# A change to a kernel

A Trainium2 kernel in Tile for eight cores. Each change is traced through the code before it is run; then its result is given, and at the end why.

## The inputs

From the reference program:

~~~python
kernel_name = 'mk_prb_d1_jaxref_r4_49d362'
~~~

The reference program's inputs, by name, type and shape, before any split over the cores:

~~~text
L0_attn_x: bfloat16 [4, 512, 512]
L0_attn_Win: bfloat16 [2048, 512]
L0_attn_Wconv: bfloat16 [1024, 1, 4]
L0_attn_bconv: bfloat16 [1024]
L0_attn_Wx: bfloat16 [160, 1024]
L0_attn_Wdt: bfloat16 [1024, 128]
L0_attn_bdt: bfloat16 [1024]
L0_attn_Wout: bfloat16 [512, 1024]
L0_attn_A_log: bfloat16 [1024, 16]
L0_attn_D: bfloat16 [1024]
L0_ffn_w_gating: bfloat16 [2, 512, 2048]
L0_ffn_w_linear: bfloat16 [2048, 512]
~~~

## The kernel

This version passes the check below.

~~~python
import concourse.bass as bass
import concourse.tile as tile
from concourse import mybir
from concourse.libnrt import PhysicalAddress, get_dma_mask_from_physical, logical_to_physical_core_id
from concourse.masks import make_identity
BF = mybir.dt.bfloat16
F16 = mybir.dt.float16
F32 = mybir.dt.float32
I16 = mybir.dt.int16
AF = mybir.ActivationFunctionType
ALU = mybir.AluOpType
POOL = mybir.EngineType.Pool
ORDERED = {mybir.EngineType.PE, mybir.EngineType.Activation, mybir.EngineType.DVE, POOL}
GROUPS = [list(range(8))]
L = 512
H = 512
NT = 4
ND = 4
N = 16
R = 128
NK = 8
TS = 384
EPS = 1e-5
S8 = 2.0 ** -8
RC = 1.5 * 2.0 ** 30
XC = 512 + 128
def input_shard_spec():
    b = ("core_a", "core_b")
    return {
        "L0_attn_x": (b, None, None),
        "L0_attn_Wconv": ("hbm", None, None),
        "L0_attn_bconv": ("hbm",),
        "L0_attn_Wx": (None, "hbm"),
        "L0_attn_Wdt": ("hbm", None),
        "L0_attn_bdt": ("hbm",),
        "L0_attn_Wout": (None, "hbm"),
        "L0_attn_A_log": ("hbm", None),
        "L0_attn_D": ("hbm",),
        "L0_ffn_w_gating": (None, None, "hbm"),
        "L0_ffn_w_linear": ("hbm", None),
    }
def _send(arm, cc, dst, src, peer_rank, sem):
    lg = arm.logical
    pp = logical_to_physical_core_id(lg - lg % 8 + peer_rank, arm.node_id_4, trn_type="TRN2")
    pa = PhysicalAddress.from_phys(pp)
    mask = get_dma_mask_from_physical(arm.pa.phys, pp)
    cc.remote_dma(dst, src, remote_sem=sem, pid=pa.pnc, routing_id=arm.pa.rid, dma_engine_mask=mask)
    return bin(mask).count("1")
def kernel(tc: tile.TileContext, ins: dict, outs: list) -> None:
    nc = tc.nc
    x_d, Win_d = ins["L0_attn_x"], ins["L0_attn_Win"]
    out_d = outs[0]
    half = nc.sync.partition_id() % 2
    with (
        tc.sbuf_pool(name="sb", bufs=1) as sb,
        tc.sbuf_pool(name="wk", bufs=2) as wk,
        tc.tile_pool(name="dr", bufs=1, space=bass.MemoryType.DRAM) as dr,
        tc.psum_pool(name="ps", bufs=2) as ps,
        tc.manual_schedule(engines=ORDERED),
    ):
        V, S, P, T = nc.vector, nc.scalar, nc.gpsimd, nc.tensor
        x = sb.tile([128, NT, H], BF, name="x")
        for h in range(2):
            nc.sync.dma_start(out=x[:, 2 * h:2 * h + 2], in_=x_d[0, 256 * h:256 * h + 256].rearrange("(t p) h -> p t h", p=128))
        win = sb.tile([128, 8, H], BF, name="win", tag="s1")
        nc.sync.dma_start(out=win[:, 0:4, :], in_=Win_d[bass.ds(half * 512, 512), :].rearrange("(t p) h -> p t h", p=128))
        wx = sb.tile([128, H], BF, name="wx")
        wx2 = sb.tile([32, H], BF, name="wx2")
        wcv = sb.tile([128, ND, 4], BF, name="wcv")
        smal = sb.tile([128, 3, ND], BF, name="smal")
        alog = sb.tile([128, ND, N], BF, name="alog")
        S.dma_start(out=wcv[:], in_=ins["L0_attn_Wconv"][:, :, :].rearrange("(t p) o k -> p t (o k)", p=128))
        for i, k in ((0, "L0_attn_bconv"), (1, "L0_attn_bdt"), (2, "L0_attn_D")):
            S.dma_start(out=smal[:, i, :], in_=ins[k][:].rearrange("(t p) -> p t", p=128))
        S.dma_start(out=wx[:], in_=ins["L0_attn_Wx"][0:128, :])
        S.dma_start(out=wx2[:], in_=ins["L0_attn_Wx"][128:160, :])
        S.dma_start(out=alog[:], in_=ins["L0_attn_A_log"][:, :].rearrange("(t p) n -> p t n", p=128))
        nc.sync.dma_start(out=win[:, 4:8, :], in_=Win_d[bass.ds(half * 512 + 1024, 512), :].rearrange("(t p) h -> p t h", p=128))
        wdt = sb.tile([128, ND, R], BF, name="wdt")
        nc.sync.dma_start(out=wdt[:], in_=ins["L0_attn_Wdt"][:, :].rearrange("(t p) r -> p t r", p=128))
        wg = sb.tile([128, 2, 4, 1024], BF, name="wg", tag="big")
        for g in range(2):
            nc.sync.dma_start(out=wg[:, g], in_=ins["L0_ffn_w_gating"][g].rearrange("(k p) f -> p k f", p=128))
        wl = sb.tile([128, NK, H], BF, name="wl")
        nc.sync.dma_start(out=wl[:], in_=ins["L0_ffn_w_linear"][:, :].rearrange("(k p) f -> p k f", p=128))
        wo = sb.tile([128, 4, H], BF, name="wo")
        nc.sync.dma_start(out=wo[:], in_=ins["L0_attn_Wout"][:, :].rearrange("(k p) f -> p k f", p=128))
        wz = sb.tile([128, 512], BF, name="wz", tag="s10")
        V.memset(wz[:], 0.0)
        idb = sb.tile([128, 128], BF, name="idb")
        make_identity(nc, idb[:])
        hsp = sb.tile([128, ND, L + 4], BF, name="hsp", tag="s5")
        P.memset(hsp[:, :, 0:4], 0.0)
        xp = sb.tile([128, XC], BF, name="xp")
        xr = sb.tile([128, XC], BF, name="xr")
        wcf = sb.tile([128, ND, 4], F32, name="wcf")
        sm = sb.tile([128, 3, ND], F32, name="sm")
        dgc = sb.tile([128, ND, 4, 128], BF, name="dgc", tag="s6")
        dgD = sb.tile([128, ND, 128], BF, name="dgD")
        NDA = 7
        dAs = [sb.tile([128, 2 * L], F32, name=f"dA{i}") for i in range(NDA)]
        for t_ in dAs:
            P.memset(t_[:, 0:L + 1:L], 0.0)
        warm = sb.tile([128, 1], F32, name="warm")
        P.memset(warm[:], 1.0)
        aneg = sb.tile([128, ND, N], F32, name="aneg")
        S.activation(warm[:], warm[:], AF.Sqrt)
        P.tensor_copy(wcf[:], wcv[:])
        P.tensor_copy(sm[:], smal[:])
        for d in (0, 2, 3):
            for k in range(4):
                P.tensor_scalar(dgc[:, d, k, :], idb[:], wcf[:, d, k:k + 1], None, ALU.mult)
        idh = sb.tile([128, 128], F16, name="idh")
        P.tensor_copy(idh[:], idb[:])
        idx = sb.tile([128, 128], BF, name="idx")
        P.tensor_scalar(idx[:], idb[:], 2.0 ** -17, None, ALU.mult)
        for d in range(ND):
            P.tensor_scalar(dgD[:, d, :], idb[:], sm[:, 2, d:d + 1], None, ALU.mult)
        def pst(tag, dt=F32, cols=L):
            return ps.tile([128, cols], dt, name=tag, tag=tag)
        def warmup(n):
            p = pst("mm")
            for _ in range(n):
                T.matmul(p[:], wz[:, 0:128], wz[:], start=True, stop=True)
        def transp(dst, srcs, ident, dt, eng, tag):
            p = pst(tag, dt)
            w = 0
            for s in srcs:
                rows = s.shape[0]
                T.transpose(p[:, w:w + rows], s, ident[:rows, :rows])
                w += rows
            src = p[:, :w]
            if len(dst.shape) == 3:
                src = src.rearrange("p (k t) -> p k t", k=dst.shape[1])
            if eng == "v":
                V.tensor_copy(dst, src)
            else:
                S.copy(dst, src)
        def qround(ap):
            v = ap.bitcast(I16)
            V.tensor_scalar(v, v, RC, RC, ALU.add, ALU.subtract)
        winT = sb.tile([128, 4, 1024], BF, name="winT")
        xnT = sb.tile([128, 4, L], BF, name="xnT", tag="s8")
        xqT = sb.tile([128, 4, L], F16, name="xqT", tag="s11")
        st = sb.tile([128, NT, 6], F32, name="st")
        mv = sb.tile([128, NT, 2], F32, name="mv")
        rs = sb.tile([128, NT], F32, name="rs")
        rs8 = sb.tile([128, NT], F32, name="rs8")
        xn = sb.tile([128, NT, H], BF, name="xn", tag="s3")
        xq = sb.tile([128, NT, H], F16, name="xq", tag="s4")
        wxT = sb.tile([128, ND, 160], BF, name="wxT")
        wdtT = sb.tile([128, 512], BF, name="wdtT")
        for h in (0, 1):
            hh = slice(2 * h, 2 * h + 2)
            for t in (2 * h, 2 * h + 1):
                V.bn_stats(st[:, t, :], x[:, t, :])
                V.bn_aggr(mv[:, t, :], st[:, t, :])
            V.tensor_scalar(rs[:, hh], mv[:, hh, 1], EPS, None, ALU.add)
            S.activation(rs[:, hh], rs[:, hh], AF.Sqrt)
        for t in range(NT):
            if t % 2 == 0:
                V.reciprocal(rs[:, t:t + 2], rs[:, t:t + 2])
            V.tensor_scalar(xn[:, t, :], x[:, t, :], mv[:, t, 0:1], rs[:, t:t + 1], ALU.subtract, ALU.mult)
        warmup(13)
        pwx = pst("mm", BF, 4 * 160)
        for d in range(ND):
            T.transpose(pwx[:, d * 160:d * 160 + 128], wx[:, d * 128:(d + 1) * 128], idb[:])
            T.transpose(pwx[:, d * 160 + 128:(d + 1) * 160], wx2[:, d * 128:(d + 1) * 128], idb[0:32, 0:32])
        S.copy(wxT[:].rearrange("p d c -> p (d c)"), pwx[:])
        pwi = ps.tile([128, 4, L], BF, name="db", tag="db")
        for k in range(4):
            for e in range(4):
                T.transpose(pwi[:, k, e * 128:(e + 1) * 128], win[:, e, k * 128:(k + 1) * 128], idb[:])
        for k in (0, 2):
            S.copy(winT[:, k:k + 2, 0:512], pwi[:, k:k + 2, :])
        pxn = ps.tile([128, 4, L], BF, name="db", tag="db")
        for t in range(NT):
            for k in range(4):
                T.transpose(pxn[:, k, t * 128:(t + 1) * 128], xn[:, t, k * 128:(k + 1) * 128], idb[:])
        warmup(4)
        for k in (0, 2):
            V.tensor_copy(xnT[:, k:k + 2, :], pxn[:, k:k + 2, :])
        S.activation(aneg[:], alog[:], AF.Exp)
        S.activation(warm[:], warm[:], AF.Silu)
        u = sb.tile([128, ND, L], BF, name="u")
        def hs(d, eng):
            p = pst("mm")
            for k in range(4):
                T.matmul(p[:], winT[:, k, d * 128:(d + 1) * 128], xnT[:, k, :], start=(k == 0), stop=(k == 3))
            if eng == "s":
                S.copy(hsp[:, d, 4:], p[:])
            else:
                V.tensor_copy(hsp[:, d, 4:], p[:])
        def conv(d):
            p = pst("y")
            for k in range(4):
                T.matmul(p[:], dgc[:, d, k, :], hsp[:, d, 1 + k:1 + k + L], start=(k == 0), stop=(k == 3))
            return p
        cva = sb.tile([128, L], F32, name="cva", tag="s7")
        def conv_ew(d, eng):
            a = cva[:]
            eng.tensor_scalar(a, hsp[:, d, 1:1 + L], wcf[:, d, 0:1], None, ALU.mult)
            for k in range(1, 4):
                eng.scalar_tensor_tensor(a, hsp[:, d, 1 + k:1 + k + L], wcf[:, d, k:k + 1], a, ALU.mult, ALU.add)
            return a
        def silu(d, p):
            S.activation(u[:, d, :], p, AF.Silu, bias=sm[:, 0, d:d + 1])
        wgq = wg[:].bitcast(F16)
        wlq = wl[:].bitcast(F16)
        def quant(eng, q, w):
            eng.tensor_scalar(q, w, S8, None, ALU.mult)
            v = w.bitcast(I16)
            eng.tensor_scalar(v, v, RC, RC, ALU.add, ALU.subtract)
        hs(1, "v")
        c1 = conv_ew(1, V)
        quant(V, wgq[:, 0], wg[:, 0])
        hs(0, "s")
        hs(2, "s")
        c0 = conv(0)
        silu(0, c0[:])
        hs(3, "s")
        c2 = conv(2)
        silu(2, c2[:])
        transp(wdtT[:], [wdt[:, d, :] for d in range(ND)], idb, BF, "v", "mm")
        c3 = conv(3)
        silu(1, c1)
        silu(3, c3[:])
        for k in range(2):
            transp(winT[:, k, 512:1024], [win[:, 4 + e, k * 128:(k + 1) * 128] for e in range(4)], idb, BF, "v", "mm")
        V.tensor_scalar(aneg[:], aneg[:], -1.0, None, ALU.mult)
        pa = ps.tile([128, 2, L], F32, name="db", tag="db")
        order = (0, 2, 1, 3)
        for d in order:
            T.matmul(pa[:, 0, :], wxT[:, d, 0:128], u[:, d, :], start=(d == 0), stop=(d == 3))
        for t in range(NT):
            for d in order:
                T.matmul(pa[:, 1, t * 32:(t + 1) * 32], u[:, d, t * 128:(t + 1) * 128], wxT[:, d, 128:160], start=(d == 0), stop=(d == 3))
        V.tensor_copy(xp[:, 0:512], pa[:, 0, :])
        V.tensor_copy(xp[:, 512:640], pa[:, 1, 0:128])
        for k in (2, 3):
            transp(winT[:, k, 512:1024], [win[:, 4 + e, k * 128:(k + 1) * 128] for e in range(4)], idb, BF, "s", "mm")
        V.tensor_scalar(rs8[:], rs[:], S8, None, ALU.mult)
        for t in range(NT):
            V.tensor_scalar(xq[:, t, :], x[:, t, :], mv[:, t, 0:1], rs8[:, t:t + 1], ALU.subtract, ALU.mult)
        qround(xq[:])
        with tc.collective(replica_groups=GROUPS, shared_outs=[xr[:]], sems=1, alternate_barrier_sems=True) as cc:
            for arm in tc.SwitchCoreId([POOL]):
                _send(arm, cc, xr[:], xp[:], (arm.logical % 8) ^ 1, cc.sems[0])
            cc.wait_inc(cc.sems[0], 16, acquire=[xr[:]], expected_ns=2000)
        sg = sb.tile([128, ND, L], BF, name="sg")
        def f_sg(d, act=False):
            p = pst("mm" if act else "y")
            for k in range(4):
                T.matmul(p[:], winT[:, k, 512 + d * 128:512 + (d + 1) * 128], xnT[:, k, :], start=(k == 0), stop=(k == 3))
            if act:
                S.activation(sg[:, d, :], p[:], AF.Silu)
            else:
                S.copy(sg[:, d, :], p[:])
        f_sg(0, True)
        f_sg(1, True)
        S.activation(warm[:], warm[:], AF.Softplus)
        dtin = sb.tile([128, L], BF, name="dtin", tag="s10")
        V.tensor_add(dtin[:], xp[:, 0:512], xr[:, 0:512])
        bt = sb.tile([128, NT, N], F32, name="bt")
        ctm = sb.tile([128, NT, N], BF, name="ctm")
        bc0 = xp[:, 512:640].rearrange("p (t n) -> p t n", t=NT)
        bc1 = xr[:, 512:640].rearrange("p (t n) -> p t n", t=NT)
        V.tensor_add(bt[:], bc0[:, :, 0:16], bc1[:, :, 0:16])
        V.tensor_add(ctm[:], bc0[:, :, 16:32], bc1[:, :, 16:32])
        ct = sb.tile([16, L], BF, name="ct")
        cdr = dr.tile([16, L], BF, name="cdr")
        cb = sb.tile([128, N, L], BF, name="cb")
        dg = sb.tile([128, NT, N, 128], BF, name="dg")
        for a, b in ((2, 4), (4, 8), (8, 16)):
            for t in range(NT):
                P.affine_select(dg[:, t, a:b, :], bt[:, t, a:b].unsqueeze(2).to_broadcast([128, b - a, 128]), [[0, b - a], [1, 128]],
                                ALU.is_equal, 0.0, base=0, channel_multiplier=-1)
        dt = sb.tile([128, ND, L], F32, name="dt", tag="s1")
        du = sb.tile([128, ND, L], BF, name="du")
        duT = sb.tile([128, NT, ND, 128], BF, name="duT")
        def dt_mm(d, tag):
            p = pst(tag)
            T.matmul(p[:], wdtT[:, d * 128:(d + 1) * 128], dtin[:], start=True, stop=True)
            return p
        def dt_act(d, p):
            S.activation(dt[:, d, :], p[:], AF.Softplus, bias=sm[:, 1, d:d + 1])
        def diag_b(n):
            for t in range(NT):
                V.tensor_scalar(dg[:, t, n, :], idb[:], bt[:, t, n:n + 1], None, ALU.mult)
        dt_act(0, dt_mm(0, "mm"))
        diag_b(0)
        diag_b(1)
        V.tensor_mul(du[:, 0, :], dt[:, 0, :], u[:, 0, :])
        pct = pst("mm", BF)
        for t in range(NT):
            T.transpose(pct[0:16, t * 128:(t + 1) * 128], ctm[:, t, :], idb[:])
        V.tensor_copy(ct[:], pct[0:16, :])
        nc.sync.dma_start(out=cdr[:], in_=ct[:])
        for n0 in range(0, N, 4):
            nc.sync.dma_start(out=cb[:, n0:n0 + 4, :], in_=cdr[n0:n0 + 4, :].unsqueeze(0).to_broadcast([128, 4, L]))
        gu = sb.tile([128, NK, L], F16, name="gu")
        up = sb.tile([128, NK, L], F16, name="up")
        woT = sb.tile([128, ND, H], BF, name="woT", tag="s6")
        ffo = sb.tile([128, NT, H], BF, name="ffo", tag="s4")
        yg = sb.tile([128, ND, L], BF, name="yg", tag="s5")
        part1 = sb.tile([128, 3 * H], BF, name="part1", tag="s3")
        part2 = sb.tile([128, H], BF, name="part2")
        zero = sb.tile([128, 8], F32, name="zero")
        P.memset(zero[:], 0.0)
        hl = sb.tile([128, 2, N], BF, name="hl")
        def f_in(g, j):
            p = pst("mm")
            for k in range(4):
                T.matmul(p[:], wgq[:, g, k, j * 128:(j + 1) * 128], xqT[:, k, :], start=(k == 0), stop=(k == 3))
            S.mul((gu, up)[g][:, j, :], p[:], 256.0)
        def f_xq(t):
            transp(xqT[:, :, t * 128:(t + 1) * 128], [xq[:, t, k * 128:(k + 1) * 128] for k in range(4)], idh, F16, "v", "mm")
        def f_gelu():
            S.activation(sg[:, 2:4], sg[:, 2:4], AF.Silu)
            for a in (0, 4):
                S.activation(gu[:, a:a + 4, :], gu[:, a:a + 4, :], AF.Gelu_apprx_tanh, scale=256.0)
        def f_act(a):
            V.tensor_mul(up[:, a:a + 4, :], up[:, a:a + 4, :], gu[:, a:a + 4, :])
            qround(up[:, a:a + 4, :])
        fd = {}
        def f_down(t, q):
            if q == 0:
                fd[t] = pst("mm")
                T.matmul(fd[t][:], idx[:], x[:, t, :], start=True, stop=False)
            for j in range(4 * q, 4 * q + 4):
                T.matmul(fd[t][:], up[:, j, t * 128:(t + 1) * 128], wlq[:, j, :], start=False, stop=(j == NK - 1))
            if q == 1:
                S.mul(ffo[:, t, :], fd[t][:], 65536.0)
        def f_wo(d):
            transp(woT[:, d, :], [wo[:, k, d * 128:(d + 1) * 128] for k in range(4)], idb, BF, "s", "mm")
        def g_du(d):
            P.tensor_mul(du[:, d, :], dt[:, d, :], u[:, d, :])
        def g_duT(d, eng="s"):
            transp(duT[:, :, d, :], [du[:, d, t * 128:(t + 1) * 128] for t in range(NT)], idb, BF, eng, "mm")
        items, groups = [], []
        for d in range(ND):
            for n0 in range(0, N, 2):
                items.append((d, list(range(n0, n0 + 2)), 0, L if d < 2 else TS, 0))
                if n0 % 4 == 0:
                    groups.append((d, list(range(n0, n0 + 4)), [len(items) - 1, len(items)]))
        for d in (2, 3):
            for ns in (range(0, 6), range(6, 11), range(11, 16)):
                items.append((d, list(ns), TS, L, 1))
                groups.append((d, list(ns), [len(items) - 1]))
        NI = len(items)
        gof = {i: g for g, (_, _, its) in enumerate(groups) for i in its}
        dbp, hhs, hcs, py, zeroed = {}, {}, {}, {}, {}
        def shape(i):
            d, ns, t0, t1, c = items[i]
            return d, ns, t0, t1, c, t1 - t0 + c
        def g_db(i):
            d, ns, t0, t1, c, w = shape(i)
            p = ps.tile([128, 1024], F32, name="db", tag="db")
            dbp[i] = p
            for j, n in enumerate(ns):
                for t in range(t0 // 128, t1 // 128):
                    a = j * w + c + t * 128 - t0
                    cuts = [a, 512, a + 128] if a < 512 < a + 128 else [a, a + 128]
                    for b, e in zip(cuts, cuts[1:]):
                        T.matmul(p[:, b:e], duT[:, t, d, :], dg[:, t, n, b - a:e - a], start=True, stop=True)
            if c:
                lo = sum(1 for j in range(len(ns)) if j * w < 512)
                for a, b in ((0, lo), (lo, len(ns))):
                    T.matmul(p[:, a * w:(b - 1) * w + 1:w], idb[:], hl[:, d - 2, ns[a]:ns[a] + b - a], start=True, stop=True)
        def g_exp(i):
            d, ns, t0, t1, c, w = shape(i)
            da = dAs[i % NDA]
            if zeroed.get(i % NDA, L) != w:
                S.copy(da[:, w:(len(ns) - 1) * w + 1:w], zero[:, 0:len(ns) - 1])
                zeroed[i % NDA] = w
            for j, n in enumerate(ns):
                S.activation(da[:, j * w + 1:(j + 1) * w], dt[:, d, t0 + 1 - c:t1], AF.Exp, scale=aneg[:, d, n:n + 1])
        def g_scan(i):
            d, ns, t0, t1, c, w = shape(i)
            g = gof[i]
            if i == groups[g][2][0]:
                hhs[g] = wk.tile([128, 2048], BF, name="hh", bufs=3)
            k = (i - groups[g][2][0]) * 2 * w
            m = len(ns) * w
            V.tensor_tensor_scan(hhs[g][:, k:k + m], dAs[i % NDA][:, 0:m], dbp[i][:, 0:m], 0.0, ALU.mult, ALU.add)
        def g_hc(g, eng):
            d, ns, its = groups[g]
            _, _, t0, t1, c, w = shape(its[0])
            m = len(ns)
            hv = hhs[g][:, 0:m * w].rearrange("p (n l) -> p n l", n=m)
            hcs[g] = wk.tile([128, 2048], BF, name="hc", bufs=3)
            if t1 == TS:
                eng.tensor_copy(hl[:, d - 2, ns[0]:ns[0] + m], hv[:, :, TS - 1])
            eng.tensor_mul(hcs[g][:, 0:m * (t1 - t0)].rearrange("p (n l) -> p n l", n=m), hv[:, :, c:], cb[:, ns[0]:ns[0] + m, t0:t1])
        def g_y(g):
            d, ns, its = groups[g]
            _, _, t0, t1, c, w = shape(its[0])
            l = t1 - t0
            if ns[0] == 0:
                py[d, t0] = pst("y")
                T.matmul(py[d, t0][:, 0:l], dgD[:, d, :], u[:, d, t0:t1], start=True, stop=False)
            for j, n in enumerate(ns):
                T.matmul(py[d, t0][:, 0:l], idb[:], hcs[g][:, j * l:(j + 1) * l], start=False, stop=(n == N - 1))
        def g_yg(d, t0, t1):
            V.tensor_mul(yg[:, d, t0:t1], py[d, t0][:, 0:t1 - t0], sg[:, d, t0:t1])
        po = {}
        def o_acc(t, d):
            if d is None:
                po[t] = pst("mm")
                T.matmul(po[t][:], idb[:], ffo[:, t, :], start=True, stop=False)
            else:
                T.matmul(po[t][:], yg[:, d, t * 128:(t + 1) * 128], woT[:, d, :], start=False, stop=(d == ND - 1))
        def o_out(t, eng):
            dst = part1[:, t * H:(t + 1) * H] if t < 3 else part2[:]
            (S.copy if eng is S else eng.tensor_copy)(dst, po[t][:])
        prt1 = sb.tile([128, 3 * H], BF, name="prt1", tag="s11")
        prt2 = sb.tile([128, H], BF, name="prt2", tag="s10")
        ev1 = sb.tile([128, 4 * 3 * H], BF, name="ev1", tag="big")
        ev2 = sb.tile([128, 4 * H], BF, name="ev2", tag="s8")
        def fill():
            xfill = x_d[0].rearrange("(p t) h -> p (t h)", p=128)
            for k in range(3):
                nc.sync.dma_start(out=ev1[:, k * 2048:(k + 1) * 2048], in_=xfill)
            nc.sync.dma_start(out=ev2[:], in_=xfill)
            nc.sync.dma_start(out=prt1[:], in_=xfill[:, 0:1536])
            nc.sync.dma_start(out=prt2[:], in_=xfill[:, 0:512])
        def links(arm, ranks):
            return sum(bin(get_dma_mask_from_physical(
                logical_to_physical_core_id(arm.logical - arm.logical % 8 + r, arm.node_id_4, trn_type="TRN2"), arm.pa.phys)).count("1") for r in ranks)
        units = {}
        def put(i, f, *a):
            units.setdefault(i, []).append((f, a))
        for d in range(1, ND):
            put(8 * d - 5, g_duT, d)
        put(12, g_yg, 0, 0, L)
        put(20, g_yg, 1, 0, L)
        put(28, g_yg, 2, 0, TS)
        put(3, V.tensor_scalar, wgq[:, 1], wg[:, 1], S8, None, ALU.mult)
        put(5, qround, wg[:, 1])
        put(8, V.tensor_scalar, wlq, wl[:], S8, None, ALU.mult)
        put(10, qround, wl[:])
        order = [(f_in, 0, j) for j in range(NK)] + [(f_in, 1, j) for j in range(NK)]
        for (f, *a), k in zip(order, (1, 2, 4, 5, 5, 6, 7, 8, 8, 9, 10, 10, 11, 12, 12, 13)):
            put(k, f, *a)
        put(13, f_gelu)
        put(18, f_act, 0)
        put(20, f_act, 4)
        for d, k in enumerate((21, 23, 25, 27)):
            put(k, f_wo, d)
        for k, (t, q) in zip((19, 21, 21, 22, 23, 24, 25, 26), ((0, 0), (0, 1), (1, 0), (1, 1), (2, 0), (2, 1), (3, 0), (3, 1))):
            put(k, f_down, t, q)
        for d in (None, 0, 1):
            put(28, o_acc, 0, d)
        put(29, o_acc, 0, 2)
        for d in (None, 0, 1, 2):
            put(29, o_acc, 1, d)
        LOOK = 6
        g_exp(0)
        f_sg(2)
        f_sg(3)
        g_duT(0, "v")
        f_xq(0)
        f_xq(1)
        g_db(0)
        f_xq(2)
        f_xq(3)
        g_db(1)
        pdt = {d: dt_mm(d, "y" if d < 3 else "mm") for d in (1, 2, 3)}
        for i in range(1, LOOK):
            g_exp(i)
        for d in (1, 2, 3):
            dt_act(d, pdt[d])
        def step(i):
            g_scan(i)
            g = gof[i]
            if i == groups[g][2][-1]:
                if g in (0, 3, 6):
                    g_du(g // 3 + 1)
                g_hc(g, V if g == 15 or g >= 18 else P)
            if i + 2 < NI:
                g_db(i + 2)
            for g in range(14):
                if groups[g][2][-1] + 3 == i:
                    g_y(g)
            if i + LOOK < NI:
                g_exp(i + LOOK)
            for f, a in units.get(i, ()):
                f(*a)
        for i in range(32):
            step(i)
        g_y(14)
        g_y(15)
        step(32)
        g_yg(3, 0, TS)
        for t in range(3):
            if t == 2:
                for d in (None, 0, 1, 2):
                    o_acc(t, d)
            o_acc(t, 3)
            o_out(t, S)
        fill()
        step(33)
        g_y(16)
        with tc.collective(replica_groups=GROUPS, shared_outs=[prt1[:], prt2[:], ev1[:], ev2[:]], sems=4, alternate_barrier_sems=True) as cc:
            def pair(prt, part, sem):
                for arm in tc.SwitchCoreId([POOL]):
                    me = arm.logical % 8
                    if me % 2:
                        _send(arm, cc, prt[:], part[:], me ^ 1, sem)
                    else:
                        if me == 0 and part is part1:
                            cc.wait_entry_barrier(synchronizes=[])
                        cc.wait_inc(sem, links(arm, [me ^ 1]), acquire=[prt[:]], expected_ns=2000)
            def gather(ev, width, sem):
                for arm in tc.SwitchCoreId([POOL]):
                    me = arm.logical % 8
                    if me == 0:
                        cc.wait_inc(sem, links(arm, [2, 4, 6]), acquire=[ev[:]])
                    elif me % 2 == 0:
                        _send(arm, cc, ev[:, me // 2 * width:(me // 2 + 1) * width], ev[:, 0:width], 0, sem)
            pair(prt1, part1, cc.sems[0])
            step(34)
            g_y(17)
            step(35)
            for d in (None, 0, 1):
                o_acc(3, d)
            g_y(18)
            V.tensor_add(ev1[:, 0:1536], prt1[:], part1[:])
            gather(ev1, 1536, cc.sems[1])
            for t in range(3):
                nc.sync.dma_start(out=out_d[:, t * 128:(t + 1) * 128, :].rearrange("b p h -> p b h"),
                                  in_=ev1[:].rearrange("p (b t h) -> p t b h", b=4, t=3)[:, t])
            step(36)
            g_yg(2, TS, L)
            g_y(19)
            step(37)
            g_y(20)
            o_acc(3, 2)
            g_y(21)
            g_yg(3, TS, L)
            o_acc(3, 3)
            o_out(3, V)
            pair(prt2, part2, cc.sems[2])
            V.tensor_add(ev2[:, 0:512], prt2[:], part2[:])
            gather(ev2, 512, cc.sems[3])
        nc.scalar.dma_start(out=out_d[:, TS:L, :].rearrange("b p h -> p b h"), in_=ev2[:].rearrange("p (b h) -> p b h", b=4))
~~~

## The check

Each version is built for the chip and then run in the instruction-level simulator with its race detector on. The run must end, and the outputs must be finite and agree with the reference within bounds. A version can fail by a data race, a semaphore race, a deadlock, NaN or inf, wrong values, a read of memory that it has not written, or a refusal by the build. The simulator fills memory that was never written with NaN and refuses most reads of bytes that still belong to an earlier tile. Tile gives a tile its slot at its first write; tiles of one tag take their slots in the order in which the code first writes them, while other ready work may be reordered; a deadlock over slots is found when the kernel is built.

## Change 1, to the kernel above

~~~diff
--- before.py
+++ after.py
@@ -445,10 +445,12 @@
         put(13, f_gelu)
         put(18, f_act, 0)
         put(20, f_act, 4)
-        for d, k in enumerate((21, 23, 25, 27)):
+        for d, k in enumerate((20, 22, 24, 27)):
             put(k, f_wo, d)
-        for k, (t, q) in zip((19, 21, 21, 22, 23, 24, 25, 26), ((0, 0), (0, 1), (1, 0), (1, 1), (2, 0), (2, 1), (3, 0), (3, 1))):
+        for k, (t, q) in zip((19, 21, 22, 23, 25, 26, 33, 34), ((0, 0), (0, 1), (1, 0), (1, 1), (2, 0), (2, 1), (3, 0), (3, 1))):
             put(k, f_down, t, q)
+        for k in range(14, 19):
+            put(k, warmup, 3)
         for d in (None, 0, 1):
             put(28, o_acc, 0, d)
         put(29, o_acc, 0, 2)
~~~

### Trace

1. The hunks, in diff order.
 a) `f_wo` moves from units (21, 23, 25, 27) to (20, 22, 24, 27). It touches PSUM tag "mm", `wo`, `woT` (tag s6).
 b) `f_down` moves from (19, 21, 21, 22, 23, 24, 25, 26) to (19, 21, 22, 23, 25, 26, 33, 34). It touches "mm", `idx`, `x`, `up`, `wlq`, `ffo` (tag s4).
 c) New: `put(k, warmup, 3)` for k = 14..18. It touches "mm" and reads `wz` (tag s10).

2. Hunk a. Unit 20 now runs `g_yg(1)`, `f_act(4)`, then `f_wo(0)`. `fd[0]` from unit 19 is still open and holds one "mm" slot of two. `f_wo(0)` takes the other and frees it through its `S.copy`. Unit 22 runs `f_wo(1)` and then `f_down(1, 0)`, with `fd[0]` closed at 21. Unit 24 has `f_wo(2)` alone, and unit 27 writes the last `woT` block. The first reader of `woT` is `o_acc(0, 0)` at unit 28, so every block read is written earlier. s6's former owner `dgc` was last read by `conv(3)`, long before. This closes.

3. Hunk b, first trips. Unit 19 runs `g_duT(3)`, then `f_down(0, 0)`, which reads `up` j = 0..3, made by `f_act(0)` at 18. `f_down(0, 1)` at 21 reads j = 4..7, made by `f_act(4)` at 20. Tiles 1 and 2 open and close at 22/23 and 25/26. Not more than two "mm" tiles are open at any of these units.

4. Hunk b, last trip. Do units 33 and 34 find a free "mm" slot? `po[0]` and `po[1]` are opened at 28 and 29. The loop after `step(32)` finishes both with `o_out(t, S)`, and also opens and finishes `po[2]`. `fd[3]` opens in `step(33)` and is closed by `f_down(3, 1)` in `step(34)`; `po[3]` opens only after `step(35)`. So slots suffice. `fill()` has by then written `ev1`, `ev2`, `prt1`, `prt2`, on tags big, s8, s11 and s10; `f_down` reads `x`, `up`, `wl` and `idx`, none of which has such a tag. `ffo[:, 3]` is written at 34 and first read by `o_acc(3, None)`. Both units are reached, since `step(33)` and `step(34)` are called explicitly and look up `units`. This closes.

5. Hunk c, the PSUM side. Each `warmup(3)` writes an "mm" tile three times, each with `start=True, stop=True`, and nobody reads it. Units 14 to 18 hold no other open "mm" tile, because the last `f_in` is at 13 and the first `f_down` at 19. The matmul shape is the one used earlier: 128 columns stationary and 512 moving, one bank. No fault here.

6. Hunk c, the operand. Who owns `wz`'s bytes at unit 14? It is declared `wz = sb.tile([128, 512], BF, name="wz", tag="s10")` in the pool `sb` with `bufs=1`. The same tag is taken by `dtin = sb.tile([128, L], BF, name="dtin", tag="s10")` and later by `prt2`. One slot serves all three in turn. In the kernel before the change, the last `wz` reads were `warmup(13)` and `warmup(4)`, ahead of `hs`, so `wz` was released before `dtin` was written.

7. With the change, `wz` has 15 further accessors, in units 14..18. Its release depends on all of them. `V.tensor_add(dtin[:], xp[:, 0:512], xr[:, 0:512])` is the first write of `dtin`, so it must wait for that release. `dt_mm(0, "mm")` reads `dtin` on TensorE, before the main loop starts. PE is in `ORDERED`, so `tc.manual_schedule` keeps its instructions in code order, and the unit-14 warmups stand behind `dt_mm(0)`.

8. The cycle: `dtin` write waits for `wz` release; `wz` release waits for warmups of units 14..18; those warmups wait behind `dt_mm(0)` on PE; `dt_mm(0)` waits for the `dtin` write. Could the warmups move ahead? Not with PE ordered. Could another s10 slot serve? Not with `bufs=1`. Independently, DVE is ordered too, so `f_act` and every scan sit behind the blocked `tensor_add`.

9. Could it instead show as a read of bytes now belonging to `dtin`? That would need the slot handed over while `wz` still has pending readers, which a release depending on all accessors excludes. The stall comes first, while slots are allotted during the build.

10. Weighing: hunks a and b hold up. Hunk c revives a tile whose only slot is needed by a later tile that the ordered TensorE queue must consume first. The cycle holds on every schedule. The forecast is a slot deadlock found when the kernel is built.

Verdict before the run: it deadlocks (chance of passing: 3 in 100).

### Result

The version deadlocked.

~~~text
concourse.bass_interp.DeadlockException: Deadlock detected!
Tile ev1_992 (needed by I-1832, InstDMACopy from kernel.py::423) is waiting for a slot of tag 'big' of pool 'sb' (bufs=1); all of that tag's slots are held by wg_129.
Tile ev2_993 (needed by I-1835, InstDMACopy from kernel.py::424) is waiting for a slot of tag 's8' of pool 'sb' (bufs=1); all of that tag's slots are held by xnT_192.
Tile dtin_932 (needed by I-933, InstTensorTensor from kernel.py::263) is waiting for a slot of tag 's10' of pool 'sb' (bufs=1); all of that tag's slots are held by wz_136.
If the tiles on a line above must be live at the same time, raise bufs= for their tag or give some of them another tag.
Core 0, ins I-936, InstTensorTensor from kernel.py::268 deadlocked waiting for instruction I-933, InstTensorTensor from kernel.py::263 to start in instruction I-936
Core 0, ins I-937, InstTensorTensor from kernel.py::269 deadlocked waiting for instruction I-936, InstTensorTensor from kernel.py::268 to start in instruction I-937
Core 0, ins I-942, InstTensorScalarAffineSelect from kernel.py::276 deadlocked waiting for instruction I-936, InstTensorTensor from kernel.py::268 to complete in instruction I-942
Core 0, ins I-943, InstTensorScalarAffineSelect from kernel.py::276 deadlocked waiting for instruction I-936, InstTensorTensor from kernel.py::268 to complete in instruction I-943
Core 0, ins I-943, InstTensorScalarAffineSelect from kernel.py::276 deadlocked waiting for instruction I-942, InstTensorScalarAffineSelect from kernel.py::276 to start in instruction I-943
Core 0, ins I-944, InstTensorScalarAffineSelect from kernel.py::276 deadlocked waiting for instruction I-943, InstTensorScalarAffineSelect from kernel.py::276 to start in instruction I-944
~~~

## Trying a fix

Steps 7 and 8 found this. `dtin_932`, needed by I-933 at line 263, waits for 's10', held by `wz_136`; I-936 queues behind I-933. The late `put(k, warmup, 3)` reads keep `wz` alive. They need an operand outside 's10'; `x`, live until `f_down`, costs no space.

~~~diff
--- before.py
+++ after.py
@@ -119,8 +119,8 @@
         def pst(tag, dt=F32, cols=L):
             return ps.tile([128, cols], dt, name=tag, tag=tag)
-        def warmup(n):
+        def warmup(n, w=wz[:]):
             p = pst("mm")
             for _ in range(n):
-                T.matmul(p[:], wz[:, 0:128], wz[:], start=True, stop=True)
+                T.matmul(p[:], w[:, 0:128], w, start=True, stop=True)
         def transp(dst, srcs, ident, dt, eng, tag):
             p = pst(tag, dt)
@@ -451,5 +451,5 @@
             put(k, f_down, t, q)
         for k in range(14, 19):
-            put(k, warmup, 3)
+            put(k, warmup, 3, x[:, 0, :])
         for d in (None, 0, 1):
             put(28, o_acc, 0, d)
~~~

The last reads of `wz` are again `warmup(13)` and `warmup(4)`, so `dtin` can take the slot before `dt_mm(0, "mm")`. `x` has its own tag, is loaded and finite, and gives the same bf16 shapes; the product is never read. No tile is added. The remaining risk is a fault hidden behind the deadlock, chiefly `f_down(3, 0)` and `f_down(3, 1)` at 33 and 34, where an "mm" slot is free and `ffo` is written before its read. Chance of passing: 91 in 100.

The patched version passed the check.

The pass confirms that the late matmuls with `x` leave no slot cycle, and that units 33 and 34 for `f_down` hold beside them; no run tested the moved units alone. The patched version was not run on a chip. The patch cures the fault and keeps all 15 late matmuls, giving up only their zero operand. Another place to mend is the `tag="s10"` of `wz`, at the price of SBUF space; no run tried it.

## Why change 1 failed

The deciding rule comes from the slot semantics, and the message bears it out: in a tag with one slot, a later tile's first write waits for every accessor of the earlier tile, so none of those accessors may stand behind a consumer of the later tile on an ordered engine. Before the change, the last `wz` reads, `warmup(13)` and `warmup(4)`, stood ahead of `dt_mm(0, "mm")` in TensorE's code order.

On a chip. The build stops while the instructions are being ordered, so no program exists and nothing reaches a chip.

The trace in hindsight. Step 8 decided it, resting on the tag and order found in steps 6 and 7. The patched version keeps the moved `f_wo` and `f_down` units, so its pass settles the doubts closed in steps 2 to 4 for the simulator. Step 9's choice between a stall and a stale read is settled by the message.

To carry over. When a change adds a late read of an early tile in a `bufs=1` tag, find the next tile of that tag and check whether the late read must wait, for example through an ordered engine's queue or through its data, for that tile's first write or for anything that depends on it.
